# Re-ordering of score matmuls and Kn transposes in the PE attention phase, PSUM work-bank assignment for the last output and attention stages, and per-head-slot mask calls on VectorE

A Trainium2 kernel in raw Bass, reviewed for correctness before it was run.

## The reference

~~~python
import numpy as np
import jax
import jax.numpy as jnp
def _softmax(x, axis=-1):
    return jax.nn.softmax(x, axis=axis)
def _gelu(x):
    return jax.nn.gelu(x, approximate=True)
def _silu(x):
    return jax.nn.silu(x)
def _sigmoid(x):
    return jax.nn.sigmoid(x)
def _layernorm(x, axis=-1, eps=1e-05):
    m = jnp.mean(x, axis=axis, keepdims=True)
    v = jnp.var(x, axis=axis, keepdims=True)
    return (x - m) / jnp.sqrt(v + eps)
def _scatter_add(tgt, idx, src, axis=0):
    return tgt.at[idx].add(src)
def _segment_sum(src, seg, n):
    return jax.ops.segment_sum(src, seg, n)
kernel_name = 'mk_sandwich_d1_jaxref_r2_b83cda'
def setup_inputs(seed: int=0):
    np.random.seed(seed)
    _w = jnp.asarray
    def _L0_attn_setup():
        import jax, jax.numpy as jnp
        import numpy as np
        B, T, D = (2, 1024, 512)
        H = 16
        DH = D // H
        EPS = 1e-06
        def _feature_map(x):
            return jax.nn.elu(x) + 1.0
        key = jax.random.key(seed)
        ks = jax.random.split(key, 9)
        s = 0.02
        return {'x': jax.random.normal(ks[0], (B, T, D), dtype=jnp.float32), 'Wq': jax.random.normal(ks[1], (D, D), dtype=jnp.float32) * s, 'bq': jnp.zeros((D,), dtype=jnp.float32), 'Wk': jax.random.normal(ks[2], (D, D), dtype=jnp.float32) * s, 'bk': jnp.zeros((D,), dtype=jnp.float32), 'Wv': jax.random.normal(ks[3], (D, D), dtype=jnp.float32) * s, 'bv': jnp.zeros((D,), dtype=jnp.float32), 'Wo': jax.random.normal(ks[4], (D, D), dtype=jnp.float32) * s, 'bo': jnp.zeros((D,), dtype=jnp.float32)}
    _L0_attn_in = _L0_attn_setup()
    def _L0_ffn_setup():
        import jax, jax.numpy as jnp
        import numpy as np
        BLOCK_SIZE = 32
        FP6_E2M3_MAX = 7.5
        def _build_fp6_e2m3_grid():
            vals = set()
            for bits in range(64):
                s = bits >> 5 & 1
                e = bits >> 3 & 3
                m = bits & 7
                v = m / 8.0 if e == 0 else (1.0 + m / 8.0) * 2.0 ** (e - 1)
                vals.add(-v if s else v)
            return np.array(sorted(vals), dtype=np.float32)
        _GRID = jnp.asarray(_build_fp6_e2m3_grid())
        def _nearest_on_grid(x, grid):
            idx = jnp.clip(jnp.searchsorted(grid, x), 0, grid.shape[0] - 1)
            idx_lo = jnp.maximum(idx - 1, 0)
            v_hi = grid[idx]
            v_lo = grid[idx_lo]
            return jnp.where(jnp.abs(x - v_lo) <= jnp.abs(x - v_hi), v_lo, v_hi)
        def _mx_quantize(t, eps=1e-30):
            rows, K = t.shape
            blocks = t.reshape(rows, K // BLOCK_SIZE, BLOCK_SIZE)
            scales = jnp.maximum(jnp.max(jnp.abs(blocks), axis=-1) / FP6_E2M3_MAX, eps)
            q = _nearest_on_grid(blocks / scales[..., None], _GRID)
            return (q, scales)
        key = jax.random.key(seed)
        k1, k2, k3 = jax.random.split(key, 3)
        x = jax.random.normal(k1, (8, 4096, 512), dtype=jnp.float32)
        weight = jax.random.normal(k2, (512, 512), dtype=jnp.float32) * 0.02
        bias = jax.random.normal(k3, (512,), dtype=jnp.float32) * 0.02
        return {'x': x, 'weight': weight, 'bias': bias}
    _L0_ffn_in = _L0_ffn_setup()
    _d = {'L0_attn_x': _L0_attn_in['x'], 'L0_attn_Wq': _L0_attn_in['Wq'], 'L0_attn_bq': _L0_attn_in['bq'], 'L0_attn_Wk': _L0_attn_in['Wk'], 'L0_attn_bk': _L0_attn_in['bk'], 'L0_attn_Wv': _L0_attn_in['Wv'], 'L0_attn_bv': _L0_attn_in['bv'], 'L0_attn_Wo': _L0_attn_in['Wo'], 'L0_attn_bo': _L0_attn_in['bo'], 'L0_ffn_weight': _L0_ffn_in['weight'], 'L0_ffn_bias': _L0_ffn_in['bias']}
    _x0 = _d['L0_attn_x']
    _d['L0_attn_x'] = jax.random.normal(jax.random.fold_in(jax.random.key(seed), 1), (4, 4096, 512), dtype=_x0.dtype)
    del _x0
    return _d
def reference(L0_attn_x, L0_attn_Wq, L0_attn_bq, L0_attn_Wk, L0_attn_bk, L0_attn_Wv, L0_attn_bv, L0_attn_Wo, L0_attn_bo, L0_ffn_weight, L0_ffn_bias):
    def _L0_attn_ref(x, Wq, bq, Wk, bk, Wv, bv, Wo, bo):
        import jax, jax.numpy as jnp
        import numpy as np
        B, T, D = (2, 1024, 512)
        H = 16
        DH = D // H
        EPS = 1e-06
        def _feature_map(x):
            return jax.nn.elu(x) + 1.0
        b, t, d = x.shape
        q = (x @ Wq.T + bq).reshape(b, t, H, DH).transpose(0, 2, 1, 3)
        k = (x @ Wk.T + bk).reshape(b, t, H, DH).transpose(0, 2, 1, 3)
        v = (x @ Wv.T + bv).reshape(b, t, H, DH).transpose(0, 2, 1, 3)
        q = _feature_map(q)
        k = _feature_map(k)
        kv = jnp.einsum('bhtd,bhte->bhtde', k, v)
        kv_cum = jnp.cumsum(kv, axis=2)
        numerator = jnp.einsum('bhtd,bhtde->bhte', q, kv_cum)
        k_cum = jnp.cumsum(k, axis=2)
        denominator = jnp.einsum('bhtd,bhtd->bht', q, k_cum)
        denominator = jnp.maximum(denominator, EPS)[..., None]
        out = numerator / denominator
        out = out.transpose(0, 2, 1, 3).reshape(b, t, d)
        return out @ Wo.T + bo
    def _L0_ffn_ref(x, weight, bias):
        import jax, jax.numpy as jnp
        import numpy as np
        BLOCK_SIZE = 32
        FP6_E2M3_MAX = 7.5
        def _build_fp6_e2m3_grid():
            vals = set()
            for bits in range(64):
                s = bits >> 5 & 1
                e = bits >> 3 & 3
                m = bits & 7
                v = m / 8.0 if e == 0 else (1.0 + m / 8.0) * 2.0 ** (e - 1)
                vals.add(-v if s else v)
            return np.array(sorted(vals), dtype=np.float32)
        _GRID = jnp.asarray(_build_fp6_e2m3_grid())
        def _nearest_on_grid(x, grid):
            idx = jnp.clip(jnp.searchsorted(grid, x), 0, grid.shape[0] - 1)
            idx_lo = jnp.maximum(idx - 1, 0)
            v_hi = grid[idx]
            v_lo = grid[idx_lo]
            return jnp.where(jnp.abs(x - v_lo) <= jnp.abs(x - v_hi), v_lo, v_hi)
        def _mx_quantize(t, eps=1e-30):
            rows, K = t.shape
            blocks = t.reshape(rows, K // BLOCK_SIZE, BLOCK_SIZE)
            scales = jnp.maximum(jnp.max(jnp.abs(blocks), axis=-1) / FP6_E2M3_MAX, eps)
            q = _nearest_on_grid(blocks / scales[..., None], _GRID)
            return (q, scales)
        batch_shape = x.shape[:-1]
        in_features = x.shape[-1]
        x2 = x.astype(jnp.float32).reshape(-1, in_features)
        w2 = weight.astype(jnp.float32)
        xq, xs = _mx_quantize(x2)
        wq, ws = _mx_quantize(w2)
        xd = (xq * xs[..., None]).reshape(x2.shape)
        wd = (wq * ws[..., None]).reshape(w2.shape)
        out = xd @ wd.T + bias
        return out.reshape(*batch_shape, -1)
    x = L0_attn_x
    x = x + _layernorm(_L0_attn_ref(_layernorm(x, axis=-1), L0_attn_Wq, L0_attn_bq, L0_attn_Wk, L0_attn_bk, L0_attn_Wv, L0_attn_bv, L0_attn_Wo, L0_attn_bo), axis=-1)
    x = x + _layernorm(_L0_ffn_ref(_layernorm(x, axis=-1), L0_ffn_weight, L0_ffn_bias), axis=-1)
    return x
_drawn_inputs = setup_inputs
def setup_inputs(seed=0):
    import zlib
    import numpy as np
    out = dict(_drawn_inputs(seed))
    spreads = {'L0_attn_bq': (0.0, 2.0),
     'L0_attn_bk': (0.0, 2.0),
     'L0_attn_bv': (0.0, 0.1),
     'L0_attn_bo': (0.0, 0.1)}
    factors = {'L0_attn_Wq': 22.352, 'L0_attn_Wk': 5.803}
    for name, (base, spread) in spreads.items():
        noise = np.random.default_rng([zlib.crc32(name.encode()), seed]).standard_normal(out[name].shape)
        drawn = base * np.exp(spread * noise) if base else spread * noise
        out[name] = jnp.asarray(drawn.astype(out[name].dtype))
    for name, factor in factors.items():
        out[name] = (out[name] * factor).astype(out[name].dtype)
    return out
~~~

## The kernel before

This version passed the check below.

Parts that the change does not touch are left out, as marked.

~~~python
from contextlib import ExitStack
import concourse.bass as bass
from concourse import mybir
F32 = mybir.dt.float32
F32R = mybir.dt.float32r
FP8 = mybir.dt.float8e4
ALU = mybir.AluOpType
ACT = mybir.ActivationFunctionType
AX_X = mybir.AxisListType.X
P = 128
NSEQ, LEN, D = 4, 4096, 512
HEADS, DH = 16, 32
G = D // P
HPG = P // DH
TILES = LEN // P
ROWS = NSEQ * P
BLOCK = 32
NBLK = D // BLOCK
FP6_MAX = 7.5
MX_EPS = 1e-30
DEN_EPS = 1e-6
LN_EPS = 1e-5
FP8_SHIFT = 64.0
SEG = 4 + P
CARRY = 3
W0, W1, W2 = range(3)
BANK_ORDER = [
    (("o", 3), W0), (("xd", 0), W1), (("f", 0), W2), (("xd", 1), W1), (("f", 1), W0), (("xd", 2), W1),
    (("f", 2), W2), (("xd", 3), W1), (("v", 0), W0), (("den", 0), W2), (("kn", 0), W1), (("f", 3), W0),
    (("v", 1), W1), (("v", 2), W2), (("v", 3), W0), (("x", 0), W1), (("att", 0), W2),
    (("kn", 1), W0), (("o", 0), W1), (("x", 1), W0), (("att", 1), W2),
    (("kn", 2), W1), (("o", 1), W0), (("x", 2), W1), (("att", 2), W2),
    (("kn", 3), W0), (("x", 3), W1), (("o", 2), W0), (("att", 3), W2),
]
BANK_OF = dict(BANK_ORDER)
STAGES = [stage for stage, _ in BANK_ORDER]
def tile_of(stage):
    name, n = stage
    if name in ("xd", "f") or stage == ("o", 3):
        return -1
    return 1 if name == "x" else 0
def count(tile, n, per=4):
    return tile * per + n + 1
def build(nc, x, wq, wk, wv, wo, wf, bq, bk, bv, bo, bf, consts, out):
    ctx = ExitStack()
    with ctx:
        def sb(name, shape, dt=F32):
            return ctx.enter_context(nc.sbuf_tensor(name, shape, dt))
        def ps(name, shape):
            return ctx.enter_context(nc.psum_tensor(name, shape, F32))
        def sem(name):
            return ctx.enter_context(nc.semaphore(name))
        w_hi = {m: sb(f"w{m}_hi", [P, G, D], F32R) for m in "qkvof"}
        w_lo = {m: sb(f"w{m}_lo", [P, G, D], F32R) for m in "qkvof"}
        bias_q = sb("bias_q", [P, G])
        bias_k = sb("bias_k", [P, G])
        minus_bias_q = sb("minus_bias_q", [P, G])
        minus_bias_k = sb("minus_bias_k", [P, G])
        bias_v = sb("bias_v", [P, D])
        bias_o = sb("bias_o", [P, D])
        bias_f = sb("bias_f", [P, D])
        ident = sb("ident", [P, P])
        causal = sb("causal", [P, P])
        den_sel = sb("den_sel", [P, G, DH])
        bc_sel = sb("bc_sel", [P, G, P], F32R)
        minus_low = sb("minus_low", [P, 4])
        minus_half = sb("minus_half", [P, 1])
        in_seq = sb("in_seq", [P, NSEQ, SEG])
        x_in = sb("x_in", [P, NSEQ, D])
        xn = sb("xn", [P, D])
        xT_hi = sb("xT_hi", [P, G, ROWS], F32R)
        xT_lo = sb("xT_lo", [P, G, ROWS], F32R)
        exp_t = sb("exp_t", [P, 2, ROWS])
        KT = sb("KT", [P, G, NSEQ, SEG])
        QT = sb("QT", [P, G, ROWS])
        V = sb("V", [P, NSEQ, D])
        kc = sb("kc", [P, G, NSEQ, SEG])
        den = sb("den", [P, P])
        rinv = sb("rinv", [P, P])
        rinv_hi = sb("rinv_hi", [P, P], F32R)
        rden = sb("rden", [P, P], F32R)
        Kn = sb("Kn", [P, D])
        A = sb("A", [P, HPG, G, P])
        S = sb("S", [P, NSEQ, G, DH])
        past_att = sb("past_att", [P, NSEQ, HPG, P])
        oT_hi = sb("oT_hi", [P, G, P], F32R)
        oT_lo = sb("oT_lo", [P, G, P], F32R)
# ... lines 88 to 100 left out
        F_PLACE = [0, 1, 0, 2]
# ... lines 102 to 112 left out
        state_bank = ps("state_bank", [P, NSEQ, G, DH])
        score_bank = [ps(f"score{j}", [P, G, P]) for j in range(HPG)]
        ident_loaded = sem("ident_loaded")
        wf_loaded = sem("wf_loaded")
# ... lines 117 to 141 left out
        kn_tr = sem("kn_tr")
        score_mm = sem("score_mm")
        att_mm = sem("att_mm")
        st_mm = sem("st_mm")
# ... lines 146 to 177 left out
        qn_set = sem("qn_set")
        a_set = sem("a_set")
        oT_set = sem("oT_set")
        o_biased = sem("o_biased")
# ... lines 182 to 193 left out
        STAGE = {"k": V[:], "q": QT[:], "v": past_att[:].rearrange("p b j t -> p b (j t)"),
                 "o": kc[:].rearrange("p g b t -> p (g b t)")[:, 0:G * D].rearrange("p (g d) -> p g d", g=G)}
        W_DRAM = {"k": wk, "q": wq, "v": wv, "o": wo}
        W_ORDER = "kqov"
        N_SMALL = 7
        wf_bank = [work[0], work[1]]
        freed = {"x": (xT_set, 4), "v": (v_set, 4), "kn": (kn_set, 4), "o": (o_biased, 4), "xd": (xdT_set, 4),
                 "f": (f_biased, 4), "att": (oT_set, 4), "den": (den_clamped, 1)}
        def wait_apart(engine, semaphore, value):
            engine.wait_ge(semaphore, value)
# ... lines 204 to 226 left out
        def kcq(ops, g):
            return ops.tensor_tensor(tokens(kc, g), tokens(kc, g), by_seq(QT[:, g, :]), ALU.mult)
        block = ctx.enter_context(nc.Block())
        @block.sync
        def _(sp):
# ... lines 232 to 268 left out
            load(STAGE["v"], W_DRAM["v"], w_loaded["v"])
            load(causal[:], consts[:, P:2 * P], small_loaded)
            load(den_sel[:].rearrange("p g s -> p (g s)"), consts[:, 2 * P:3 * P], small_loaded)
            load(x_res[:, 0, :], consts[:, 3 * P:3 * P + D], small_loaded)
            load(minus_low[:], consts[:, 3 * P + D:3 * P + D + 4], small_loaded)
            for dst, src in ((bias_v, bv), (bias_o, bo), (bias_f, bf)):
                load(dst[:], src.to_broadcast([P, D]), small_loaded)
            turn(0, False, True, True)
            for i in range(1, TILES - 1):
# ... lines 278 to 283 left out
        def _(pe):
# ... lines 285 to 290 left out
            def by_feature(m, g):
                cols = slice(g * P, (g + 1) * P)
                return product3(score_bank[g][:].rearrange("p g t -> p (g t)"),
                                lambda c: w_hi[m][:, c, cols], lambda c: w_lo[m][:, c, cols],
                                lambda c: xT_hi[:, c, :], lambda c: xT_lo[:, c, :])
# ... lines 296 to 313 left out
            def turn(i, here, before):
# ... lines 315 to 346 left out
                def spread():
                    if cur:
# ... lines 349 to 351 left out
                        for g in range(G):
                            for b in range(NSEQ):
                                rows = slice(b * DH, (b + 1) * DH)
                                last = nc.tensor.matmul(score_bank[b][:, g, :], bc_sel[rows, g, :], rden[rows, :],
                                                        start=True, stop=True)
                                if g == G - 1:
                                    last.then_inc(bc_mm, 1)
                def scores(b):
                    if cur:
                        if b == 0:
                            pe.wait_ge(past_set, count(i, HPG - 1))
                        cols = slice(b * P, (b + 1) * P)
                        for g in range(G):
                            for j in range(HPG):
                                rows = slice(j * DH, (j + 1) * DH)
                                last = nc.tensor.matmul(score_bank[j][:, g, :], KT[rows, g, b, SEG - P:SEG],
                                                        QT[rows, g, cols], start=True, stop=True)
                                if g == G - 1:
                                    last.then_inc(score_mm, 1)
                def kn(b):
                    if cur:
                        take(pe, i, ("kn", b), here, before)
                        transposes(("kn", b), lambda g: KT[:, g, b, SEG - P:SEG]).then_inc(kn_tr, 1)
                def past_products():
                    if cur:
# ... lines 377 to 381 left out
                        for b in range(NSEQ):
                            for g in range(G):
                                for j in range(HPG):
                                    rows = slice(j * DH, (j + 1) * DH)
                                    last = nc.tensor.matmul(score_bank[j][g * DH:(g + 1) * DH, b, :], S[rows, b, g, :],
                                                            QT[rows, g, b * P:(b + 1) * P], start=True, stop=True)
                        last.then_inc(past_mm, 1)
                def attend(b):
                    if cur:
                        pe.wait_ge(a_set, count(i, b * HPG + HPG - 1, 16))
                        pe.wait_ge(v_set, count(i, b))
                        pe.wait_ge(seeded, count(i, b))
                        att = by_group(bank(("att", b))[:])
                        for j in range(HPG):
                            for g in range(G):
                                feats = slice((g * HPG + j) * DH, (g * HPG + j + 1) * DH)
                                last = nc.tensor.matmul(att[g * DH:(g + 1) * DH, j, :], V[:, b, feats],
                                                        A[:, j, g, :], start=False, stop=True,
                                                        skip_group_check=True)
                        last.then_inc(att_mm, 1)
                def state(b):
                    if cur:
# ... lines 404 to 406 left out
                        for g in range(G):
                            for j in range(HPG):
                                feats = slice((g * HPG + j) * DH, (g * HPG + j + 1) * DH)
                                last = nc.tensor.matmul(state_bank[j * DH:(j + 1) * DH, b, g, :], Kn[:, feats],
                                                        V[:, b, feats], start=False, stop=True,
# ... lines 412 to 420 left out
                    pe.wait_ge(oT_set, count(tile, b))
                    weights(i, "o")
                    by_row("o", b, oT_hi, oT_lo, slice(0, P)).then_inc(o_mm, 1)
                def xd_transposes(b):
                    if prev:
                        take(pe, i, ("xd", b), here, before)
                        pe.wait_ge(xd_set, count(i - 1, b))
                        transposes(("xd", b), lambda g: xd[:, g * P:(g + 1) * P]).then_inc(xd_tr, 1)
                def f(b):
                    if prev:
                        take(pe, i, ("f", b), here, before)
                        pe.wait_ge(xdT_set, count(i - 1, b))
                        by_row("f", b, xdT_hi[b % 2], xdT_lo[b % 2], slice(0, P)).then_inc(f_mm, 1)
                k(0)
                if prev:
                    o(i - 1, 3)
                xd_transposes(0)
                k(1)
                k(2)
                f(0)
                k(3)
                xd_transposes(1)
                q(0)
                q(1)
                f(1)
                xd_transposes(2)
                if first:
                    wf_transposes(0)
                    wf_transposes(1)
                q(2)
                q(3)
                if first:
                    wf_transposes(2)
                    wf_transposes(3)
                f(2)
                xd_transposes(3)
                v(0)
                denominators()
                kn(0)
                f(3)
                spread()
                v(1)
                past_products()
                v(2)
                scores(0)
                v(3)
                x_transposes(0)
                attend(0)
                state(0)
                kn(1)
                scores(1)
                if cur:
                    o(i, 0)
                x_transposes(1)
                attend(1)
                state(1)
                kn(2)
                scores(2)
                if cur:
                    o(i, 1)
                x_transposes(2)
                attend(2)
                state(2)
                kn(3)
                scores(3)
                x_transposes(3)
                if cur:
                    o(i, 2)
                attend(3)
                state(3)
            pe.wait_ge(ident_loaded, 16)
            for b in range(NSEQ):
                found = had_before(("x", b), {1}, set())
                if found:
                    pe.wait_ge(xT_set, count(0, found[0][1]))
                pe.wait_ge(xn_set, count(0, b))
                transposes(("x", b), lambda g: xn[:, g * P:(g + 1) * P]).then_inc(x_tr, 1)
            pe.wait_ge(seq_set, 2)
            nc.tensor.matmul(state_bank[:].rearrange("p b g e -> p (b g e)"), rinv[:],
                             in_seq[:].rearrange("p b t -> p (b t)")[:, 0:D], start=True, stop=True)
            turn(0, {0, 1}, {1})
            for i in range(1, TILES - 1):
                turn(i, {-1, 0, 1}, {-1, 0, 1})
            turn(TILES - 1, {-1, 0}, {-1, 0, 1})
            turn(TILES, {-1}, {-1, 0})
        @block.scalar
        def _(act):
            def high(m):
                act.wait_ge(w_loaded[m], 16)
                nc.scalar.copy(w_hi[m][:], STAGE[m]).then_inc(w_hi_set, 1)
            def wf_high(g):
                act.wait_ge(wf_tr, g + 1)
                nc.scalar.copy(w_hi["f"][:, g, :], wf_bank[g % 2][:]).then_inc(wf_hi_set, 1)
            def selectors():
                act.wait_ge(small_loaded, 16 * N_SMALL)
                nc.scalar.copy(bc_sel[:].rearrange("p g c -> p (g c)"), x_res[:, 0, :]).then_inc(sel_set, 1)
            def x_hi(tile, b):
                act.wait_ge(x_tr, count(tile, b))
                nc.scalar.copy(xT_hi[:, :, b * P:(b + 1) * P], by_group(bank(("x", b))[:])).then_inc(xT_hi_set, 1)
            def norm(tile, n, b, dst, src):
                act.wait_ge(rstd_set[n], count(tile, b))
                return nc.scalar.activation(dst, src, ACT.Identity, bias=shift[n][:, b:b + 1],
                                            scale=rs[n][:, b:b + 1])
            def x_norm(tile, b):
                if b > 0:
                    act.wait_ge(x_tr, count(tile, b - 1))
                elif not (isinstance(tile, int) and tile == 0):
                    act.wait_ge(x_tr, count(tile - 1, 3))
                norm(tile, "x", b, xn[:], x_in[:, b, :]).then_inc(xn_set, 1)
            def turn(i, prev, cur, nxt):
                first = isinstance(i, int) and i == 0
                def clamped_exp(m, g, mm, added, clamped, exp_done):
                    minus_bias = {"q": minus_bias_q, "k": minus_bias_k}[m]
                    act.wait_ge(mm, count(i, g))
                    if added is not None:
                        act.wait_ge(*added)
                    y = score_bank[g][:].rearrange("p g t -> p (g t)")
                    nc.scalar.activation(exp_t[:, g % 2, :], y, ACT.Relu, bias=minus_bias[:, g:g + 1],
                                         scale=-1.0).then_inc(clamped, 1)
# ... lines 540 to 555 left out
                def carry(g):
                    if cur:
                        act.wait_ge(scanned, count(i, g))
                        nc.scalar.copy(KT[:, g, :, CARRY], kc[:, g, :, SEG - 1]).then_inc(kc_set, 1)
                def kn(b):
                    if cur:
                        act.wait_ge(kn_tr, count(i, b))
                        if b > 0:
                            act.wait_ge(st_mm, count(i, b - 1))
                        elif not first:
                            act.wait_ge(st_mm, count(i - 1, NSEQ - 1))
                        nc.scalar.copy(Kn[:], bank(("kn", b))[:]).then_inc(kn_set, 1)
                def o_hi(b):
                    if cur:
                        act.wait_ge(att_mm, count(i, b))
                        nc.scalar.copy(oT_hi[:], by_group(bank(("att", b))[:])).then_inc(oT_hi_set, 1)
                def past(j):
                    if cur:
                        act.wait_ge(past_mm, count(i, 0, 1))
                        nc.scalar.copy(past_att[:, :, j, :], score_bank[j][:]).then_inc(past_set, 1)
                def seed(b):
                    if cur:
                        take(act, i, ("att", b), {0}, set())
                        if b == 0:
                            act.wait_ge(past_set, count(i, HPG - 1))
                        nc.scalar.copy(bank(("att", b))[:],
                                       past_att[:, b, :, :].rearrange("p j t -> p (j t)")).then_inc(seeded, 1)
                def state():
# ... lines 584 to 635 left out
                xd_hi(3)
                kn(0)
                f_norm(1)
                for j in range(HPG):
                    past(j)
                seed(0)
# ... lines 642 to 647 left out
                seed(1)
                kn(1)
                if nxt:
                    x_norm(i + 1, 1)
                    x_hi(i + 1, 1)
                o_hi(1)
                if nxt:
                    x_norm(i + 1, 2)
                kn(2)
                f_norm(3)
                if cur:
# ... lines 659 to 663 left out
                if nxt:
                    x_norm(i + 1, 3)
                kn(3)
                if nxt:
                    x_hi(i + 1, 3)
# ... lines 669 to 687 left out
        def _(dve):
# ... lines 689 to 697 left out
            def quantise_wf():
# ... lines 699 to 707 left out
                nc.vector.tensor_scalar(ws, w_amax[:], FP8_SHIFT / FP6_MAX, FP8_SHIFT * MX_EPS,
                                        ALU.mult, ALU.max).then_inc(wf_quantised, 1)
                dve.wait_ge(wf_quantised, 2)
                nc.vector.reciprocal(rws, ws).then_inc(wf_quantised, 1)
                dve.wait_ge(wf_quantised, 3)
                nc.vector.tensor_tensor(w8, wf_blocks, rws.unsqueeze(2).to_broadcast(wide), ALU.mult,
                                        saturate=False).then_inc(w8_set, 1)
                dve.wait_ge(w8_set, 1)
                nc.vector.tensor_tensor(wf_blocks, w8, ws.unsqueeze(2).to_broadcast(wide),
                                        ALU.mult).then_inc(wf_quantised, 1)
            def join(tile, n, b):
                if n == "x" and not (isinstance(tile, int) and tile == 0):
# ... lines 720 to 734 left out
            def turn(i, prev, cur, nxt):
                first = isinstance(i, int) and i == 0
                def phi(dst, g, bias_plus_1, exp_done, done):
                    dve.wait_ge(exp_done, count(i, g))
                    nc.vector.scalar_tensor_tensor(dst, by_seq(score_bank[g][:].rearrange("p g t -> p (g t)")),
                                                   bias_plus_1[:, g:g + 1], by_seq(exp_t[:, g % 2, :]),
                                                   ALU.add, ALU.max).then_inc(done, 1)
                def phi_k(g):
                    if cur:
                        phi(tokens(KT, g), g, bias_k_plus_1, k_exp, k_set)
                def phi_q(g):
                    if cur:
                        phi(by_seq(QT[:, g, :]), g, bias_q_plus_1, q_exp, q_set)
                def scan(g):
                    if cur:
                        dve.wait_ge(k_set, count(i, g))
                        if not first:
                            dve.wait_ge(kc_set, count(i - 1, g))
                        elif g == 0:
                            dve.wait_ge(carry_zeroed, 1)
                            dve.wait_ge(seq_set, 2)
                        nc.vector.tensor_tensor_scan(kc[:, g, :, :].rearrange("p b t -> p (b t)"),
                                                     in_seq[:].rearrange("p b t -> p (b t)"),
                                                     KT[:, g, :, :].rearrange("p b t -> p (b t)"),
                                                     0.0, ALU.mult, ALU.add).then_inc(scanned, 1)
                def product(g):
                    if cur:
                        dve.wait_ge(q_set, count(i, g))
                        dve.wait_ge(kc_set, count(i, g))
                        kcq(nc.vector, g).then_inc(kcq_set[1], 1)
                def v_bias(b):
                    if cur:
                        dve.wait_ge(v_mm, count(i, b))
                        nc.vector.tensor_tensor(V[:, b, :], bank(("v", b))[:], bias_v[:], ALU.add).then_inc(v_set, 1)
                def clamp():
                    if cur:
                        dve.wait_ge(den_mm, count(i, 0, 1))
                        nc.vector.tensor_scalar(den[:], bank(("den", 0))[:, 0:P], DEN_EPS, None,
                                                ALU.max).then_inc(den_clamped, 1)
                def invert():
                    if cur:
                        dve.wait_ge(den_clamped, count(i, 0, 1))
                        nc.vector.reciprocal(rinv[:], den[:]).then_inc(den_inverted, 1)
                        dve.wait_ge(den_inverted, count(i, 0, 1))
                        nc.vector.tensor_copy(rinv_hi[:], rinv[:]).then_inc(rden_hi_set, 1)
                        dve.wait_ge(rden_hi_set, count(i, 0, 1))
                        nc.vector.scalar_tensor_tensor(rden[:], rinv_hi[:].bitcast(F32), minus_low[:, 0:1], rinv[:],
                                                       ALU.mult, ALU.add).then_inc(rden_set, 1)
                def divide(b):
                    if cur:
                        dve.wait_ge(bc_mm, count(i, b))
                        cols = slice(b * P, (b + 1) * P)
                        nc.vector.tensor_tensor(QT[:, :, cols], score_bank[b][:], QT[:, :, cols],
                                                ALU.mult).then_inc(qn_set, 1)
                def mask(b):
                    if cur:
                        for j in range(HPG):
                            dve.wait_ge(score_mm, count(i, b * HPG + j, 16))
                            nc.vector.tensor_tensor(A[:, j, :, :], score_bank[j][:],
                                                    causal[:].unsqueeze(1).to_broadcast([P, G, P]),
                                                    ALU.mult).then_inc(a_set, 1)
                def o_lo(b):
                    if cur:
                        dve.wait_ge(oT_hi_set, count(i, b))
                        nc.vector.tensor_tensor(oT_lo[:], by_group(bank(("att", b))[:]), oT_hi[:].bitcast(F32),
                                                ALU.subtract).then_inc(oT_set, 1)
                def o_bias(tile, b):
                    dve.wait_ge(o_mm, count(tile, b))
                    if b >= 2:
                        dve.wait_ge(q8_set, count(tile, b - 2))
                    nc.vector.tensor_tensor(o_buf[:, b % 2, :], bank(("o", b))[:], bias_o[:],
                                            ALU.add).then_inc(o_biased, 1)
                def o_seen(tile, b):
                    dve.wait_ge(o_biased, count(tile, b))
                    nc.vector.bn_stats(bn["o"][:, b, :], o_buf[:, b % 2, :]).then_inc(seen["o"], 1)
                def r_seen(tile, b):
                    dve.wait_ge(r_set, count(tile, b))
                    nc.vector.bn_stats(bn["r"][:, b, :], x_res[:, b, :]).then_inc(seen["r"], 1)
                def blocks(b):
                    return o_buf[:, b % 2, :].rearrange("p (n k) -> p n k", k=BLOCK)
                def greatest(tile, b):
                    dve.wait_ge(r_normed, count(tile, b))
                    nc.vector.tensor_reduce(amax[:, b, :], blocks(b), AX_X, ALU.max,
                                            apply_absolute_value=True).then_inc(amax_set, 1)
                def scale(tile, b):
                    dve.wait_ge(amax_set, count(tile, b))
                    nc.vector.tensor_scalar(xs[:, b, :], amax[:, b, :], FP8_SHIFT / FP6_MAX, FP8_SHIFT * MX_EPS,
                                            ALU.mult, ALU.max).then_inc(xs_set, 1)
                    dve.wait_ge(xs_set, count(tile, b))
                    nc.vector.reciprocal(rxs[:, b, :], xs[:, b, :]).then_inc(rxs_set, 1)
                def quantise(tile, b):
                    wait_apart(dve, rxs_set, count(tile, b))
                    nc.vector.tensor_tensor(q8[:, b, :].rearrange("p (n k) -> p n k", k=BLOCK), blocks(b),
                                            rxs[:, b, :].unsqueeze(2).to_broadcast([P, NBLK, BLOCK]),
                                            ALU.mult, saturate=False).then_inc(q8_set, 1)
                def xd_lo(b):
                    if prev:
                        dve.wait_ge(xdT_hi_set, count(i - 1, b))
                        nc.vector.tensor_tensor(xdT_lo[b % 2], by_group(bank(("xd", b))[:]),
                                                xdT_hi[b % 2].bitcast(F32), ALU.subtract).then_inc(xdT_set, 1)
                def f_bias(b):
                    if prev:
                        dve.wait_ge(f_mm, count(i - 1, b))
                        if b < 3:
                            stores = (i - 1) * F_PLACE.count(F_PLACE[b]) + b // 2
                            dve.wait_ge(f_place_free[F_PLACE[b]], 16 * (1 + stores))
                        nc.vector.tensor_tensor(f_out[b], bank(("f", b))[:], bias_f[:], ALU.add).then_inc(f_biased, 1)
                def f_seen(b):
                    if prev:
                        dve.wait_ge(f_biased, count(i - 1, b))
# ... lines 845 to 900 left out
                f_bias(1)
                if prev:
                    quantise(i - 1, 3)
                scan(3)
                xd_lo(2)
                f_seen(1)
                phi_q(1)
                if nxt:
                    x_seen(i + 1, 1)
                phi_q(2)
                if nxt:
                    widen(i + 1, "x", 0)
                if prev:
                    join(i - 1, "f", 1)
                if first:
                    wf_low(2)
                    wf_low(3)
                product(2)
                phi_q(3)
                product(3)
                xd_lo(3)
                if first:
                    dve.wait_ge(small_loaded, 16 * N_SMALL)
                f_bias(2)
                v_bias(0)
                if prev:
                    widen(i - 1, "f", 1)
                f_seen(2)
                clamp()
                if prev:
                    join(i - 1, "f", 2)
                invert()
                divide(0)
                divide(1)
                divide(2)
                divide(3)
                if nxt:
                    join(i + 1, "x", 1)
                f_bias(3)
                v_bias(1)
                f_seen(3)
                if nxt:
                    x_seen(i + 1, 2)
                    widen(i + 1, "x", 1)
                    join(i + 1, "x", 2)
                    x_seen(i + 1, 3)
                if prev:
                    widen(i - 1, "f", 2)
                v_bias(2)
                mask(0)
                v_bias(3)
                if prev:
                    join(i - 1, "f", 3)
                    widen(i - 1, "f", 3)
                if nxt:
                    x_lo(i + 1, 0)
                o_lo(0)
                if nxt:
                    join(i + 1, "x", 3)
                    widen(i + 1, "x", 2)
                mask(1)
                if cur:
                    o_bias(i, 0)
                    o_seen(i, 0)
                if nxt:
                    x_lo(i + 1, 1)
                if cur:
                    join(i, "o", 0)
                o_lo(1)
                if cur:
                    widen(i, "o", 0)
                if nxt:
                    widen(i + 1, "x", 3)
                mask(2)
                if cur:
                    o_bias(i, 1)
                    r_seen(i, 0)
                    o_seen(i, 1)
                if nxt:
                    x_lo(i + 1, 2)
                o_lo(2)
                if cur:
                    join(i, "r", 0)
                    widen(i, "r", 0)
                mask(3)
                if cur:
                    join(i, "o", 1)
                if nxt:
                    x_lo(i + 1, 3)
                if cur:
                    widen(i, "o", 1)
                    greatest(i, 0)
                    scale(i, 0)
                    quantise(i, 0)
                o_lo(3)
                if cur:
                    o_bias(i, 2)
                    r_seen(i, 1)
                    join(i, "r", 1)
                    widen(i, "r", 1)
                    o_seen(i, 2)
                    join(i, "o", 2)
                    widen(i, "o", 2)
            for b in range(NSEQ):
                x_seen(0, b)
                join(0, "x", b)
                widen(0, "x", b)
            x_lo(0, 0)
            x_lo(0, 1)
            dve.wait_ge(qk_bias_loaded, 16 * 2)
            nc.vector.tensor_scalar(bias_q_plus_1[:], bias_q[:], 1.0, None, ALU.add)
            nc.vector.tensor_scalar(bias_k_plus_1[:], bias_k[:], 1.0, None, ALU.add)
            nc.vector.tensor_scalar(minus_bias_q[:], bias_q[:], -1.0, None, ALU.mult)
            nc.vector.tensor_scalar(minus_bias_k[:], bias_k[:], -1.0, None, ALU.mult).then_inc(minus_set, 1)
            low("k")
            x_lo(0, 2)
            x_lo(0, 3)
            turn(0, False, True, True)
            for i in range(1, TILES - 1):
                turn(i, True, True, True)
            turn(TILES - 1, True, True, False)
            turn(TILES, True, False, False)
        @block.gpsimd
        def _(pool):
            def rstd(tile, n, b):
                pool.wait_ge(var_set[n], count(tile, b))
                nc.gpsimd.tensor_tensor(rs[n][:, b:b + 1], ve[n][:, b:b + 1], minus_half[:],
                                        ALU.pow).then_inc(rs_set[n], 1)
                wait_apart(pool, rs_set[n], count(tile, b))
                nc.gpsimd.tensor_scalar(shift[n][:, b:b + 1], mv[n][:, b, 0:1], rs[n][:, b:b + 1], -1.0,
                                        ALU.mult, ALU.mult).then_inc(rstd_set[n], 1)
            def turn(i, prev, cur, nxt):
                def residual(tile, b):
                    pool.wait_ge(x_res_loaded[b], 16 * count(tile, 0, 1))
# ... lines 1035 to 1037 left out
                def dequantise(tile, b):
# ... lines 1039 to 1043 left out
                    nc.gpsimd.tensor_tensor(xd[:].rearrange("p (n k) -> p n k", k=BLOCK),
                                            q8[:, b, :].rearrange("p (n k) -> p n k", k=BLOCK),
                                            xs[:, b, :].unsqueeze(2).to_broadcast([P, NBLK, BLOCK]),
                                            ALU.mult).then_inc(xd_set, 1)
                def product(g):
                    if cur:
# ... lines 1050 to 1113 left out
def shape_constants(np):
    ident = np.eye(P, dtype=np.float32)
    causal = np.triu(np.ones((P, P), np.float32))
    gather = np.zeros((P, G, DH), np.float32)
    spread = np.zeros((P, G, P), np.float32)
    low = np.zeros((P, 4), np.float32)
    for p in range(P):
        for g in range(G):
            for part in (0, HEADS):
                gather[p, g, part + g * HPG + p // DH] = 1.0
        s = p % DH
        spread[p, s % HEADS // HPG, s % HPG * DH:(s % HPG + 1) * DH] = 1.0
        low[p] = -1.0 if s >= HEADS else 0.0
    return np.concatenate([ident, causal, gather.reshape(P, -1), spread.reshape(P, -1), low], axis=1)
def kernel(L0_attn_x, L0_attn_Wq, L0_attn_bq, L0_attn_Wk, L0_attn_bk, L0_attn_Wv, L0_attn_bv,
           L0_attn_Wo, L0_attn_bo, L0_ffn_weight, L0_ffn_bias):
# ... lines 1130 to 1134 left out
    def by_head_in_group(w):
        return np.ascontiguousarray(np.asarray(w).T.reshape(G, HPG, DH, D).transpose(0, 2, 1, 3).reshape(P, HPG, D))
    def row(v):
        return np.asarray(v).reshape(1, D)
# ... lines 1139 to 1150 left out
    args = [nc.dram_tensor(f"in_{n}", a.shape, F32, kind="ExternalInput").ap() for n, a in arrays.items()]
    out = nc.dram_tensor("out", (NSEQ, LEN, D), F32, kind="ExternalOutput").ap()
# ... lines 1153 to 1156 left out
~~~

## The change

The change shortens the per-tile chain of scores, mask and attend. The score matmuls of sequences 1, 2 and 3 are each issued before that sequence's Kn transposes, so VectorE can start masking while PE transposes. The work banks of `("o", 2)` and `("att", 3)` are swapped, so the third output projection follows `att` 2, which it must await anyway, and the seed of `att` 3 no longer waits for that bank to be drained. `mask` now takes the head slot as an argument, so its four instructions can be placed one by one.

~~~diff
--- before.py
+++ after.py
@@ -29,9 +29,9 @@
     (("f", 2), W2), (("xd", 3), W1), (("v", 0), W0), (("den", 0), W2), (("kn", 0), W1), (("f", 3), W0),
     (("v", 1), W1), (("v", 2), W2), (("v", 3), W0), (("x", 0), W1), (("att", 0), W2),
     (("kn", 1), W0), (("o", 0), W1), (("x", 1), W0), (("att", 1), W2),
     (("kn", 2), W1), (("o", 1), W0), (("x", 2), W1), (("att", 2), W2),
-    (("kn", 3), W0), (("x", 3), W1), (("o", 2), W0), (("att", 3), W2),
+    (("kn", 3), W0), (("x", 3), W1), (("o", 2), W2), (("att", 3), W0),
 ]
 BANK_OF = dict(BANK_ORDER)
 STAGES = [stage for stage, _ in BANK_ORDER]
 def tile_of(stage):
@@ -466,24 +466,24 @@
                 v(3)
                 x_transposes(0)
                 attend(0)
                 state(0)
+                scores(1)
                 kn(1)
-                scores(1)
                 if cur:
                     o(i, 0)
                 x_transposes(1)
                 attend(1)
                 state(1)
+                scores(2)
                 kn(2)
-                scores(2)
                 if cur:
                     o(i, 1)
                 x_transposes(2)
                 attend(2)
                 state(2)
+                scores(3)
                 kn(3)
-                scores(3)
                 x_transposes(3)
                 if cur:
                     o(i, 2)
                 attend(3)
@@ -785,15 +785,14 @@
                         dve.wait_ge(bc_mm, count(i, b))
                         cols = slice(b * P, (b + 1) * P)
                         nc.vector.tensor_tensor(QT[:, :, cols], score_bank[b][:], QT[:, :, cols],
                                                 ALU.mult).then_inc(qn_set, 1)
-                def mask(b):
-                    if cur:
-                        for j in range(HPG):
-                            dve.wait_ge(score_mm, count(i, b * HPG + j, 16))
-                            nc.vector.tensor_tensor(A[:, j, :, :], score_bank[j][:],
-                                                    causal[:].unsqueeze(1).to_broadcast([P, G, P]),
-                                                    ALU.mult).then_inc(a_set, 1)
+                def mask(b, j):
+                    if cur:
+                        dve.wait_ge(score_mm, count(i, b * HPG + j, 16))
+                        nc.vector.tensor_tensor(A[:, j, :, :], score_bank[j][:],
+                                                causal[:].unsqueeze(1).to_broadcast([P, G, P]),
+                                                ALU.mult).then_inc(a_set, 1)
                 def o_lo(b):
                     if cur:
                         dve.wait_ge(oT_hi_set, count(i, b))
                         nc.vector.tensor_tensor(oT_lo[:], by_group(bank(("att", b))[:]), oT_hi[:].bitcast(F32),
@@ -946,9 +945,12 @@
                     x_seen(i + 1, 3)
                 if prev:
                     widen(i - 1, "f", 2)
                 v_bias(2)
-                mask(0)
+                mask(0, 0)
+                mask(0, 1)
+                mask(0, 2)
+                mask(0, 3)
                 v_bias(3)
                 if prev:
                     join(i - 1, "f", 3)
                     widen(i - 1, "f", 3)
@@ -957,9 +959,12 @@
                 o_lo(0)
                 if nxt:
                     join(i + 1, "x", 3)
                     widen(i + 1, "x", 2)
-                mask(1)
+                mask(1, 0)
+                mask(1, 1)
+                mask(1, 2)
+                mask(1, 3)
                 if cur:
                     o_bias(i, 0)
                     o_seen(i, 0)
                 if nxt:
@@ -970,9 +975,12 @@
                 if cur:
                     widen(i, "o", 0)
                 if nxt:
                     widen(i + 1, "x", 3)
-                mask(2)
+                mask(2, 0)
+                mask(2, 1)
+                mask(2, 2)
+                mask(2, 3)
                 if cur:
                     o_bias(i, 1)
                     r_seen(i, 0)
                     o_seen(i, 1)
@@ -981,9 +989,12 @@
                 o_lo(2)
                 if cur:
                     join(i, "r", 0)
                     widen(i, "r", 0)
-                mask(3)
+                mask(3, 0)
+                mask(3, 1)
+                mask(3, 2)
+                mask(3, 3)
                 if cur:
                     join(i, "o", 1)
                 if nxt:
                     x_lo(i + 1, 3)
~~~

## The check

The check is the build for the chip, then a run in the instruction-level simulator with its race detector on. The run must end, and the outputs must be finite and agree with the reference within bounds. The ways it can end:

A. it passes
B. a data race: two accesses to the same memory (SBUF, PSUM or DRAM) that nothing orders, a PSUM bank conflict among them
C. a semaphore race: a wait that different increments can meet, or an increment or clear that is not ordered with a wait and can change what the wait sees
D. deadlock or hang: instructions wait on each other for ever, whether the build finds the cycle, the simulator stops, or the run times out
E. NaN or inf turns up in an output or on the way
F. wrong values: finite, but they differ from the reference by more than the check allows
G. a read of memory that was never written or still holds another tile's data, or an access out of bounds
H. the build refuses the kernel: no space, an operand or instruction that the hardware rules do not allow, or a check of the builder such as low-precision accumulation
I. the chip stops the program with an error

## The review, before the run

**PSUM written-bits of the att banks (least trusted).** `seed(b)` has ScalarE copy `past_att` into the att bank. `attend(b)` then adds to it with `start=False, stop=True, skip_group_check=True`. By the Trainium skill's PSUM page, a ScalarE write does not touch the has_written bits. A matmul without the start flag adds only where the bit is set and overwrites where it is clear. The seed therefore survives only if the bank's previous PE user left all 512 columns set.

- Before the change, all four att stages used W2 after `("v", 2)`. `v` is presumably a `by_row` product with one start over the full 512 columns, which sets every bit. Attends 0 to 3 never clear any.
- After the change, `("att", 3)` sits in W0, and its predecessor there is `("kn", 3)`, because `("o", 2)` no longer comes between. `kn` runs `transposes(("kn", b), lambda g: KT[:, g, b, SEG - P:SEG])`, four 128-column transposes into one bank.
- The helper's body is not shown. If each transpose carries its own start, as the visible `start=True` score matmuls do, each one clears the bits of the whole 2 KiB bank and sets only its own 128 columns. After g=3, columns 0–383 are clear and 384–511 are set.
- `att[g * DH:(g + 1) * DH, j, :]` occupies column block j. For j=0,1,2 the attend overwrites the seed, and only j=3 accumulates.
- Sequence 3 then loses the past contribution of 12 of its 16 heads from tile 1 on; on tile 0 the past should be zero. The output layernorm does not hide such a loss. All values stay finite, and no semaphore is involved.
- The escape is a helper that starts only at g=0, or a full-bank write between `kn` 3 and `att` 3. The bank table shows no such write.

**Bank hand-over by semaphore.**
- `att` 3 now follows `kn` 3, so `seed(3)` waits for `kn_set` 4i+4. ScalarE raises it itself in `kn(3)`. `seed(2)`, the `x_hi` of sequence 2 and the `if cur:` body fill four of the five hidden lines before `kn(3)`. `seed(3)` also needed `o_hi(2)` ahead of it in the old order, so it does not fit there and must come after `kn(3)`. No self-wait.
- `o` 2 in W2 follows `att` 2 and needs `oT_set` 4i+3, which `o(i, 2)` awaits anyway.
- Next turn, `o` 3 in W0 follows `att` 3 (`oT_set` 4i+4, already its operand wait). `f` 0 in W2 follows `o` 2 (`o_biased` 4i+3). VectorE raises that at the end of turn i, so `f(0)` can be met.
- VectorE runs `o_lo(3)` before `o_bias(i, 2)`. `attend(3)` does not wait for `o_biased`, so there is no cycle.

**score_bank and A.** `scores(b)` overwrites banks read by `mask(b-1, j)`. `attend(b-1)` precedes it on PE and waits for `a_set` at 16i+4(b-1)+4, so all four masks are done. `mask(b, j)` overwrites `A[:, j]` only after `score_mm`, which follows `attend(b-1)` in PE order. Safe.

**kn after scores.** `kn(1)` waits for `v_set` from `v_bias(3)`, `kn(2)` for `o_biased` of `o` 0, and `kn(3)` for `o_biased` of `o` 1. VectorE issues those after masks 0, 1 and 2 respectively. None depends on a later PE instruction. Safe.

**Mask split.** There are still four calls per b, in order j=0..3, with the same waits and 16 `a_set` increments per tile. No count changes.

**Kn, oT_hi and oT_lo.** `kn` on ScalarE still waits for `st_mm` of b-1. `o_hi(3)` waits for `att_mm` 4i+4, after `o(i, 2)` on PE. Safe.

**Shapes, space, dtypes.** No tile, dtype or access pattern changes. The banks are the same three full ones, so the build has nothing new to refuse.

Chances: A 20%, B 4%, C 1%, D 4%, E 1%, F 68%, G 1%, H 1%, I 0%.
Forecast: F.

## The result

The version gave wrong values.

~~~text
output 0 (4, 4096, 512): relative error 1.149e-01 (under 2e-2 is asked for); farthest at (3, 2572, 499): 1.7306430339813232 for 0.19603848457336426
~~~

## The repair

A later version passed the same check. Against the failing version:

~~~diff
--- before.py
+++ after.py
@@ -292,19 +292,20 @@
                 cols = slice(g * P, (g + 1) * P)
                 return product3(score_bank[g][:].rearrange("p g t -> p (g t)"),
                                 lambda c: w_hi[m][:, c, cols], lambda c: w_lo[m][:, c, cols],
                                 lambda c: xT_hi[:, c, :], lambda c: xT_lo[:, c, :])
             def by_row(m, b, hi, lo, cols):
                 return product3(bank((m, b))[:], lambda c: hi[:, c, cols], lambda c: lo[:, c, cols],
                                 lambda c: w_hi[m][:, c, :], lambda c: w_lo[m][:, c, :])
             def transposes(stage, src):
                 for g in range(G):
-                    last = nc.tensor.transpose(bank(stage)[:, g * P:(g + 1) * P], src(g), ident[:])
+                    last = nc.tensor.matmul(bank(stage)[:, g * P:(g + 1) * P], src(g), ident[:], start=(g == 0),
+                                            stop=(g == G - 1), is_transpose=True, skip_group_check=True)
                 return last
             def wf_transposes(g):
                 if g < 2:
                     pe.wait_ge(wf_quantised, 4)
                 else:
                     pe.wait_ge(wf_lo_set, g - 1)
                 for c in range(G):
                     last = nc.tensor.transpose(wf_bank[g % 2][:, c * P:(c + 1) * P], A[:, c, g, :], ident[:])
                 last.then_inc(wf_tr, 1)
~~~

## Why

**The fault.** `("kn", 3)` leaves its PSUM bank with the written-bits of three column blocks clear. The new bank order makes `("att", 3)` the next user of that bank.

`seed(b)` has ScalarE copy `past_att` into the att bank. `attend(b)` then adds the in-tile products with `start=False, stop=True`. The Trainium skill's page "PSUM — Partial Sum Buffer" says that ScalarE writes do not change the written-bits. It also says that a matmul without the start flag adds where the bit is set and overwrites where it is clear. So the seed survives only if the last PE user of the bank left all its bits set.

**Before the change.** `("att", 3)` was in W2, after `("att", 2)`, `("att", 1)`, `("att", 0)` and `("v", 2)`. The attends use no start flag, so they clear nothing. `("v", 2)` must have left all 512 columns set, and the passing run agrees.

**After the change.** The W0 entries end `("kn", 3), W0`, then `("att", 3), W0`. `("o", 2)`, which used to follow `("kn", 3)` there, is now in W2. `kn(3)` makes four transposes into columns `g * P` to `(g + 1) * P`. With a start flag on each:

- g=0 clears the bank and sets columns 0–127.
- g=1 clears the bank and sets 128–255.
- g=2 clears the bank and sets 256–383.
- g=3 clears the bank and sets 384–511.

Only columns 384–511 end with their bits set. The transposes write all 128 partitions, so this holds in all four quadrants.

`seed(3)` writes its data and changes no bit. `attend(3)` writes `att[g * DH:(g + 1) * DH, j, :]`, which is column block j. For j = 0, 1 and 2 it overwrites the seed, and only j = 3 adds. Twelve of the 16 heads of sequence 3 lose everything from earlier tiles.

**The message.** The farthest element is (3, 2572, 499), in sequence 3. Token 2572 is 20 × 128 + 12, so row 12 of tile 20. For the lost heads that row keeps 13 tokens of the numerator (12 earlier ones in the tile and itself), while the denominator covers all 2573. The values stay finite, and no semaphore or ordering rule is broken, so only the comparison objects.

**The repair.** Its one change is in `transposes`: `start=(g == 0)` and `stop=(g == G - 1)` in place of `nc.tensor.transpose` for each block. The start at g=0 clears the bank. The transposes at g=1, 2 and 3 then find clear bits, overwrite, and set them. The transposed data are the same, and all 512 columns end set, so `attend(3)` adds onto the seed in every block.

This is a cure. `start=` is the line that matters, and the page gives `stop` no effect on the bits. `is_transpose=True` keeps the operation a transpose. `skip_group_check=True`, by its name, turns off a check and no part of the arithmetic.

The repair keeps the bank swap, the scores-before-`kn` order and the split `mask`. That version passes, so none of these fails the check by itself. The swap only exposed the state that `transposes` left behind. `wf_transposes` keeps its old calls.

**Not settled.** The message names one element, so it does not show that only sequence 3 and only those heads were wrong. The default flags of `nc.tensor.transpose` are not printed; they are inferred from the repair. Moving `("att", 3)` back to W2 and `("o", 2)` back to W0, as in the earlier passing version, should also work (not run with the new order of scores and `kn`).

## On a chip

Yes, it would do harm: on trn2 the same seed would be overwritten, giving wrong attention for sequence 3 with no error raised. The Trainium skill's PSUM page supports this with measurements: a start clears the bits of the whole 2 KiB bank, an fp32 transpose sets the bits of its own outputs, and ScalarE writes change no bit. That each old transpose carried a start is inferred from the repair.

## The review in hindsight

The review named both the letter and the cause before the run. The deciding step was to ask which PE instruction last wrote the bank under a `start=False` group, and to read `BANK_ORDER` for the new predecessor: "its predecessor there is `("kn", 3)`, because `("o", 2)` no longer comes between". From there it counted the bits block by block to columns 384–511, and it predicted the loss in sequence 3 for 12 of 16 heads. The worst element lies in sequence 3.

It stated openly that the body of `transposes` was not visible and named what would save the kernel, "a helper that starts only at g=0". That is what the repair does.

One step rested on inference, not on a printed line: the placing of `seed(3)` after `kn(3)`, argued from what could fill five hidden lines. The run ended with outputs, so it did not hang there.

## What to carry to other kernels

When a change moves a PSUM stage to another bank, check more than the semaphore hand-over: the bank also hands over its written-bits. If the stage seeds the bank from ScalarE or VectorE and accumulates with `start=False`, find the last PE write with a start in that bank and those quadrants, and work out which columns it and the PE writes after it left set. Several fp32 transposes or matmuls packed side by side into one bank and the same quadrants, each with its own start, leave only the last block's bits set; one start on the first leaves the bits of all those blocks set. Transposes of 1- or 2-byte elements differ: the PSUM page says that they clear the bank's bits whatever their flag, and that 1- or 2-byte-output transposes set none. In this run neither the race detector nor the finiteness check objected; the comparison with the reference did.
